# A change to a kernel

A Trainium2 kernel in raw Bass. Each change is traced through the code before it is run; then its result is given, and at the end why.

## The inputs

The reference program's inputs, by name, type and shape:

~~~text
x: float32 [16, 128, 128]
cond_1024: float32 [16, 128]
L0_cond_Wx: float32 [128, 512]
L0_cond_Wh: float32 [128, 512]
L0_cond_b: float32 [512]
L0_attn_W_theta: float32 [32, 128]
L0_attn_W_phi: float32 [32, 128]
L0_attn_W_g: float32 [128, 128]
L0_cond2_Wx: float32 [128, 512]
L0_cond2_Wh: float32 [128, 512]
L0_cond2_b: float32 [512]
L0_ffn_W1: float32 [128, 512]
L0_ffn_b1: float32 [512]
L0_ffn_W2: float32 [512, 128]
L0_ffn_b2: float32 [128]
~~~

## The kernel

This version passes the check below. Parts that the changes do not touch are left out, as marked.

~~~python
import math
from contextlib import ExitStack
import concourse.bass as bass
from concourse import mybir
def build(nc, x, cond, l1_wx, l1_wh, l1_b, w_theta, w_phi, w_g,
          l2_wx, l2_wh, l2_b, f_w1, f_b1, f_w2, f_b2, out):
    f32 = mybir.dt.float32
    bf16 = mybir.dt.bfloat16
    f16 = mybir.dt.float16
    ALU = mybir.AluOpType
    ACT = mybir.ActivationFunctionType
    NB, T, D = x.shape
    H = D
    LAT = w_theta.shape[0]
    P = 128
    CH = P // NB
    NCH = T // CH
    ITER = NCH // 2
    STEPS = 2 * CH
    NJ = f_w1.shape[1] // P
    WARM1 = [0, 0, 0, 0, 1, 3, 1, 3]
    WARM2 = [1, 1, 0, 1, 1, 1, 1, 1]
    GI, GF, GO, GG = range(4)
    GATES = [GF, GG, GI, GO]
    GINNER = [GG, GI]
    SC_OUT = 1.0 / math.sqrt(D)
    Z_UNIT = 2.0 ** 10
# ... lines 28 to 31 left out
    with ctx:
        def sb(name, shape, dt=f32):
            return ctx.enter_context(nc.sbuf_tensor(name, shape, dt))
# ... lines 35 to 39 left out
        xT = sb("xT", [P, NCH + 1, P])
# ... lines 41 to 44 left out
        ones = sb("ones", [P, P])
        wx = [sb(f"wx{n}", [P, 4 * H]) for n in (1, 2)]
        wh = [sb(f"wh{n}", [P, 4 * H]) for n in (1, 2)]
        bias = [sb(f"bias{n}", [P, 4 * H]) for n in (1, 2)]
# ... lines 49 to 54 stand in the diff
        w_inv = sb("w_inv", [P, 1])
        units = sb("units", [P, 2])
        exponent = sb("exponent", [P, 1], i32)
        scale = [sb(f"scale{n}", [P, 4]) for n in (1, 2)]
        unit_fill = [sb(f"unit_fill{n}", [P, NB]) for n in (1, 2)]
        ogate_h = sb("ogate_h", [P, NB])
        wh_parts = [sb(f"wh_parts{n}", [P, 2, 4 * H], f16) for n in (1, 2)]
        wh_rest = sb("wh_rest", [P, 4 * H])
        whf = [sb(f"whf{n}", [P, H]) for n in (1, 2)]
        wtp = sb("wtp", [P, 2, D])
        wg_rows = sb("wg_rows", [P, D])
        proj = sb("proj", [P, 2, D])
        w1 = sb("w1", [P, NJ * P])
# ... lines 68 to 70 left out
        fgate = sb("fgate", [P, NB])
        ogate = sb("ogate", [P, NB])
        scan = sb("scan", [P, 98])
        h_hi = sb("h_hi", [P, STEPS, NB], f16)
        h_lo = sb("h_lo", [P, STEPS, NB], f16)
# ... lines 76 to 79 left out
        ring = sb("ring", [P, STEPS, NB])
        hist = sb("hist", [P, NCH, P])
        rows = sb("rows", [P, 2, 2 * D])
        rows_t = sb("rows_t", [P, NB, 2 * D])
        rows0 = sb("rows0", [P, D])
        proj_at = sb("proj_at", [P, D])
        queries = sb("queries", [P, 2 * P])
        batch_of = sb("batch_of", [NB, P])
        same_batch = sb("same_batch", [P, 2 * P])
        scores = sb("scores", [P, 2 * P])
        p_batch = sb("p_batch", [P, NB, D])
        relu = sb("relu", [P, NJ, P])
        y_sb = sb("y_sb", [P, 2, D])
        gibank = [ps("gibank0"), ps("gibank1")]
        fobank = [ps("fobank0"), ps("fobank1")]
        cell = ps("cell")
        bankU, bankV, bankY = ps("bankU"), ps("bankV"), ps("bankY")
        c_scan, tanhc = cell[:, 0:3 * NB], cell[:, 3 * NB:4 * NB]
        c_psum = c_scan.rearrange("p (b k) -> p b k", k=3)[:, :, 2]
        scan_mul, scan_add = scan[:, 0:3 * NB], scan[:, 3 * NB + 1:6 * NB + 1]
        gi_slots = scan[:, 2:6 * NB + 2].rearrange("p (g b k) -> p g b k", g=2, k=3)[:, :, :, 0]
        fc_slots = scan_add.rearrange("p (b k) -> p b k", k=3)[:, :, 2]
        ident_ready = sem("ident_ready")
        weights2_loaded = sem("weights2_loaded")
        cond_loaded = sem("cond_loaded")
        rows_loaded = [sem("rows_loaded0"), sem("rows_loaded1")]
        x_transposed = sem("x_transposed")
        xT_kept = sem("xT_kept")
        cond_transposed = sem("cond_transposed")
        wtp_cleared = sem("wtp_cleared")
        bias1_cleared = sem("bias1_cleared")
        attn_w_loaded = sem("attn_w_loaded")
        proj_ready = sem("proj_ready")
        consts_ready = sem("consts_ready")
        scan_set = sem("scan_set")
        wx_ready = sem("wx_ready")
        wh_ready = sem("wh_ready")
        bias_ready = sem("bias_ready")
        wx1_loaded = sem("wx1_loaded")
        wh1_loaded = sem("wh1_loaded")
        bias1_loaded = sem("bias1_loaded")
        bias2_cleared = sem("bias2_cleared")
        set2_ready = sem("set2_ready")
        h0_kept = sem("h0_kept")
        rows_kept = sem("rows_kept")
        f_ready = [sem("f_ready1"), sem("f_ready2")]
        gi_ready = [sem("gi_ready1"), sem("gi_ready2")]
        o_ready = [sem("o_ready1"), sem("o_ready2")]
# ... lines 128 to 131 left out
        scale_made = [sem("scale_made1"), sem("scale_made2")]
        top_ready = [sem("top_ready1"), sem("top_ready2")]
        wh2_loaded = sem("wh2_loaded")
# ... lines 135 to 141 left out
        parts_ready = [sem("parts_ready1"), sem("parts_ready2")]
# ... lines 143 to 148 left out
        batch_ready = sem("batch_ready")
# ... lines 150 to 168 left out
        def gate_cols(g):
            return slice(g * H, (g + 1) * H)
# ... lines 171 to 173 left out
            return scale[layer][:, 0:1]
        def w_unit(layer):
            return scale[layer][:, 1:2]
        def h_back(layer):
# ... lines 178 to 198 stand in the diff
        def at(eng, value):
            return value if isinstance(value, int) else eng.snap(value)
# ... lines 201 to 209 stand in the diff
            def move_rows(c, slot):
                sp.wait_ge(rows_kept, c + 3)
                sp.dma_start(rows_t[c * CH:(c + 1) * CH, :, :], rows[:, slot, :]).then_inc(rows_moved[slot], 16)
            for c in range(NCH):
                if c < NCH - 1:
                    sp.wait_ge(x_transposed, c + 1)
                    sp.dma_start(x_rows[:, c % 2, :], x_ctb[min(c + 2, NCH - 1)]).then_inc(rows_loaded[c % 2], 16)
# ... lines 217 to 219 left out
            sp.sem_inc(y_stored[0], 16)
            sp.sem_inc(y_stored[1], 32)
            for slot in range(2):
                sp.sem_inc(xres_loaded[slot], 16)
                sp.sem_inc(xin_loaded[slot], 16)
            sp.wait_ge(x2_done, NB // 4)
            def bring(i, half):
                c = i * 2 + half
                sp.wait_ge(y_ready, c)
                sp.dma_start(xres[:, half:half + 1, :], x2T[:, bass.ds(c, 1), :]).then_inc(xres_loaded[half], 16)
                sp.wait_ge(x2_projected, c)
                sp.dma_start(xin[:, 1 - half:2 - half, :], x2T[:, bass.ds(c + 1, 1), :]
                             ).then_inc(xin_loaded[1 - half], 16)
            def store(c, slot, count):
                sp.wait_ge(y_copied, count + 1)
                sp.dma_start(out_tb[c], y_sb[:, slot, :]).then_inc(y_stored[slot], 16)
            sp.dma_start(xres[:, 1, :], x2T[:, 1, :]).then_inc(xres_loaded[1], 16)
            store(0, 0, 2)
            with sp.Fori(1, ITER) as i:
                bring(i, 0)
                c1 = sp.snap(i * 2 - 1)
                sp.wait_ge(y_copied, c1 + 3)
                sp.dma_start(out_tb[bass.ds(c1, 1)].rearrange("o t b d -> (o t) b d"), y_sb[:, 1, :]
                             ).then_inc(y_stored[1], 16)
                bring(i, 1)
                c2 = sp.snap(i * 2)
                sp.wait_ge(y_copied, c2 + 3)
                sp.dma_start(out_tb[bass.ds(c2, 1)].rearrange("o t b d -> (o t) b d"), y_sb[:, 0, :]
                             ).then_inc(y_stored[0], 16)
# ... lines 249 to 255 stand in the diff
            pool.wait_ge(ident_ready, 1)
            nc.gpsimd.affine_select(out=ident[:], in_=ident[:], compare_op=ALU.not_equal, fill=1.0, base=0,
                                    pattern=[[-1, P]], channel_multiplier=1).then_inc(ident_ready, 1)
            nc.gpsimd.memset(wtp[:], 0.0).then_inc(wtp_cleared, 1)
# ... lines 260 to 263 left out
            nc.gpsimd.memset(bias[1][:], 0.0).then_inc(bias2_cleared, 1)
            pool.wait_ge(bias2_cleared, 1)
            pool.dma_start(bias[1][0:1, :], l2_b.unsqueeze(0)).then_inc(weights2_loaded, 16)
            pool.dma_start(wx[1][:], l2_wx).then_inc(weights2_loaded, 16)
            pool.dma_start(wh[1][:], l2_wh).then_inc(wh2_loaded, 16)
            pool.dma_start(w1[:], f_w1).then_inc(weights2_loaded, 16)
            pool.dma_start(w2[:], f_w2.rearrange("(j p) d -> p j d", p=P)).then_inc(weights2_loaded, 16)
            pool.dma_start(b1[:], f_b1.rearrange("(j p) -> p j", p=P),
# ... lines 272 to 290 stand in the diff
        def _(pe):
            def gate_out(p, g):
                if g in (GF, GO):
                    c0 = P * (g == GO)
                    return fobank[p][:, c0:c0 + P]
                return gibank[p][:, 0:2 * P].rearrange("p (t g b) -> p t g b", g=2, b=NB)[:, :, GINNER.index(g), :]
            def step_out(p, t, g):
                if g in (GF, GO):
                    c0 = P * (g == GO) + NB * t
                    return fobank[p][:, c0:c0 + NB]
                c0 = (2 * t + GINNER.index(g)) * NB
                return gibank[p][:, c0:c0 + NB]
            def moving(tile, g):
                return tile if g in (GF, GO) else tile.rearrange("p (t b) -> p t b", b=NB)
            def bias_gate(layer, p, g):
                return nc.tensor.matmul(gate_out(p, g), bias[layer][:, gate_cols(g)],
                                        moving(ones[:, :], g),
                                        start=g in (GF, GG), stop=False, skip_group_check=True)
            def project_gate(layer, p, g, tile):
                return nc.tensor.matmul(gate_out(p, g), wx[layer][:, gate_cols(g)], moving(tile, g),
                                        start=False, stop=False, skip_group_check=True)
            def keep_warm(bank, n):
                for _ in range(n):
                    nc.tensor.matmul(bank[:, :], warm_w[:], warm_x[:], start=True, stop=True)
            def initial(layer, g):
                return nc.tensor.matmul(step_out(0, 0, g), wh[layer][:, gate_cols(g)], h0[:], start=False,
                                        stop=True, skip_group_check=True)
            def add_zeros(n):
# ... lines 319 to 328 stand in the diff
                        for part in range(2):
                            last = nc.tensor.matmul(step_out(p, t, g), wh_parts[layer][:, part, gate_cols(g)],
                                                    h[:, (s - 1) % STEPS, :],
                                                    start=False, stop=True, skip_group_check=True)
                    return last
                pe.wait_ge(h_ready[layer], count)
                nc.tensor.matmul(step_out(p, t, GF), whf[layer][:], ring[:, (s - 1) % STEPS, :],
                                 start=False, stop=True, skip_group_check=True).then_inc(f_ready[layer], 1)
                pe.wait_ge(hi_ready[layer], count)
                passes(h_hi, [GG, GI])
# ... lines 339 to 380 stand in the diff
            nc.tensor.transpose(bankY[:, P:2 * P], wg_rows[:], ident[:]).then_inc(proj_ready, 1)
            pe.wait_ge(ring_cleared, 2)
            def row_products(half, bank):
                nc.tensor.matmul(bank[:, 0:2 * D], ring[:, CH * half:CH * half + CH, :].rearrange("p t b -> p (t b)"),
                                 proj[:].rearrange("p a n -> p (a n)"), start=True, stop=True).then_inc(rows_ready, 1)
            def score_products(c0, keys, q0, n):
                return nc.tensor.matmul(bankY[:, 2 * P + c0:2 * P + c0 + n], keys, queries[:, q0:q0 + n],
                                        start=True, stop=True)
# ... lines 389 to 399 stand in the diff
                    for g in (GATES[0:1], GATES[1:])[t]:
                        bias_gate(0, 1 - p, g)
                if t == 2:
                    pe.wait_ge(xT_kept, i * 2 + (p + 2))
                    nc.tensor.matmul(bankU[:, 0:2 * P], proj_at[:], first_two, start=True, stop=True
                                     ).then_inc(queries_ready, 1)
                if t == 4:
                    pe.wait_ge(queries_kept, i * 2 + (p + 1))
                    pe.wait_ge(rows_kept, i * 2 + (p + 2))
                    score_products(0, ring[:, CH * (1 - p):CH * (2 - p), :].rearrange("p t b -> p (t b)"), 0, 2 * P
                                   ).then_inc(scores_ready, 1)
                if t in (2, 3):
                    rhs = xT[:, bass.ds(i * 2 + (p + 1), 1), :].rearrange("p c n -> p (c n)")
                    for g in (GATES[0:1], GATES[1:])[t - 2]:
                        project_gate(0, 1 - p, g, rhs)
# ... lines 415 to 431 stand in the diff
                    beside1(i, s)
            pe.wait_ge(set2_ready, SET2)
            for g in GATES:
                bias_gate(1, 0, g)
# ... lines 436 to 438 left out
            row_products(1, bankU)
            for g in GATES:
                initial(1, g)
            pe.wait_ge(scores_kept, NCH + 1)
            pe.wait_ge(rows_kept, NCH + 2)
            early_attention(rows[:, 0, D:2 * D], 0, 0, P).then_inc(early_attn_ready, 1)
            pe.wait_ge(x2_first, 1)
            project_gate(1, 0, GF, x2T[:, 0, :]).then_inc(f_ready[1], 1)
            project_gate(1, 0, GG, x2T[:, 0, :])
            project_gate(1, 0, GI, x2T[:, 0, :]).then_inc(gi_ready[1], 1)
            pe.wait_ge(f_done[1], 1)
            project_gate(1, 0, GO, x2T[:, 0, :]).then_inc(o_ready[1], 1)
            pe.sem_inc(x2_projected, 1)
            pe.wait_ge(parts_ready[1], PARTS[1])
            def outer_pair(q):
                if q >= 2:
                    pe.wait_ge(p_kept, q - 1)
                for k in range(2):
                    last = nc.tensor.matmul(OUTER_BANKS[q % len(OUTER_BANKS)][:, P * k:P * k + P],
                                            rows_t[:, 2 * q + k, 0:D], rows_t[:, 2 * q + k, D:2 * D],
                                            start=True, stop=True)
                last.then_inc(outer_ready, 1)
            hist_b = hist[:, 2:NCH, :].rearrange("p c (t b) -> p b (c t)", b=NB)
            LATE = T - STEPS
            def attend_quad(q):
# ... lines 464 to 466 left out
                elif q == 1:
                    pe.wait_ge(p_kept, NB // 2)
                for k in range(4):
                    last = nc.tensor.matmul((bankV, bankY)[q % 2][:, LATE * k:LATE * k + LATE],
                                            p_batch[:, 4 * q + k, :],
                                            hist_b[:, 4 * q + k, :], start=True, stop=True)
                last.then_inc(late_attn_ready, 1)
            def ffn_up(half, j, bank=bankU):
                return nc.tensor.matmul(bank[:, P * j:P * j + P],
                                        w1[:, j * P:j * P + P],
                                        ring[:, CH * half:CH * half + CH, :].rearrange("p t b -> p (t b)"),
                                        start=True, stop=True)
            def ffn_down(j):
                return nc.tensor.matmul(bankY[:, 0:D], relu[:, j, :], w2[:, j, :], start=False, stop=(j == NJ - 1))
            def residual(x2):
                return nc.tensor.matmul(bankY[:, 0:D], x2, ident[:], start=True, stop=False)
            for s in range(STEPS):
                if s > 0:
                    step(1, s, s, filler=0)
                if s == 0:
                    nc.tensor.matmul(bankU[:, 0:D], hist[:, 0, :], proj[:, 1, :], start=True, stop=True
# ... lines 488 to 490 left out
                if s == 1:
                    for g in GATES:
                        bias_gate(1, 1, g)
                if s == 2:
# ... lines 495 to 498 left out
                    keep_warm(bankU, 1)
# ... lines 500 to 507 left out
                if s in (4, 5, 6, 7):
                    last = project_gate(1, 1, GATES[s - 4], x2T[:, 1, :])
                if s == 7:
                    last.then_inc(x2_projected, 1)
                if s in (7, 8, 9, 10):
                    attend_quad(s - 7)
                if s in (8, 9, 10, 11):
                    bias_gate(1, 0, GATES[s - 8])
                if s == 11:
                    for j in range(NJ):
                        last = ffn_up(0, j)
                    last.then_inc(hidden_ready, 2)
                if s == 12:
                    pe.wait_ge(x2_done, NB // 4)
                    residual(x2T[:, 0, :])
                    for g in GATES:
                        last = project_gate(1, 0, g, x2T[:, 2, :])
                    last.then_inc(x2_projected, 1)
# ... lines 526 to 533 left out
                if s >= 13:
                    keep_warm(bankV, 1 + 2 * (s == 15))
            with pe.Fori(1, ITER) as i:
                for s in range(STEPS):
                    p, t = s // CH, s % CH
                    step(1, s, i * STEPS + s)
# ... lines 540 to 543 left out
                    if t == 1:
                        for j in range(2, 4):
                            last = ffn_up(1 - p, j)
                        last.then_inc(hidden_ready, 1)
# ... lines 548 to 561 left out
                    if t in (2, 3, 6, 7):
                        g = {2: GF, 3: GG, 6: GI, 7: GO}[t]
                        bias_gate(1, 1 - p, g)
                        last = project_gate(1, 1 - p, g, xin[:, 1 - p, :])
                    if t == 7:
                        last.then_inc(x2_projected, 1)
                    keep_warm(bankV, WARM2[t])
# ... lines 569 to 574 left out
            for j in range(NJ):
# ... lines 576 to 579 left out
                last = ffn_down(j)
            last.then_inc(y_ready, 1)
        @block.scalar
        def _(act):
            act.dma_start(wh[0][:], l1_wh).then_inc(wh1_loaded, 16)
            act.dma_start(wx[0][:], l1_wx).then_inc(wx1_loaded, 16)
            act.wait_ge(ident_ready, 2)
            nc.scalar.activation(warm[:], ident[:, 0:1], ACT.Sigmoid)
# ... lines 588 to 608 stand in the diff
                                     ACT.Tanh, scale=0.5 / Z_UNIT).then_inc(scan_inputs[layer], 1)
                act.wait_ge(o_ready[layer], n1)
                nc.scalar.activation(ogate[:], fobank[p][:, P + NB * t:P + NB * t + NB],
                                     ACT.Sigmoid, scale=1.0 / Z_UNIT).then_inc(o_done[layer], 1)
                act.wait_ge(c_ready[layer], n1)
                nc.scalar.activation(tanhc, c_psum, ACT.Tanh,
                                     scale=0.5).then_inc(h_inputs[layer], 1)
            def keep_rows(slot, i, c, bank=bankY):
                act.wait_ge(rows_moved[slot], i * 16 + 16)
                act.wait_ge(rows_ready, c + 1)
                nc.scalar.copy(rows[:, slot, :], bank[:, 0:2 * D]).then_inc(rows_kept, 1)
            def beside1(i, s):
                p, t = s // CH, s % CH
                if t == 1:
                    c = at(act, i * 2 + (p + 1))
                    act.wait_ge(x_transposed, i * 2 + (p + 2))
                    nc.scalar.mul(xT[:, bass.ds(c, 1), :].rearrange("p c n -> p (c n)"),
                                  bankU[:, 0:P], Z_UNIT).then_inc(xT_kept, 1)
                if t == 2:
                    keep_rows(p, i, i * 2 + p)
                if t == 3:
# ... lines 630 to 639 stand in the diff
                    beside1(i, s)
            keep_rows(0, ITER, NCH, bankU)
            for s in range(STEPS):
                step(1, s, s)
                if s == 0:
                    act.wait_ge(rows0_ready, 1)
                    nc.scalar.copy(rows0[:], bankU[:, 0:D]).then_inc(rows0_kept, 1)
# ... lines 647 to 651 left out
            with act.Fori(1, ITER) as i:
                for s in range(STEPS):
                    step(1, s, i * STEPS + s)
            for j in (1, 3):
                act.wait_ge(hidden_ready, NCH + 1 + j)
                nc.scalar.activation(relu[:, j, :], UP_BANKS[j][:, P * j:P * j + P], ACT.Relu,
# ... lines 658 to 666 stand in the diff
            nc.vector.memset(hist[:, 0:2, :], 0.0).then_inc(ring_cleared, 1)
            nc.vector.memset(units[:, 0:1], 0.5 * W_LOW * 2.0 ** 5).then_inc(units_set, 1)
            nc.vector.memset(units[:, 1:2], 0.5 * W_LOW * 2.0 ** -5).then_inc(units_set, 1)
            nc.vector.memset(exponent[:], EXPONENT).then_inc(units_set, 1)
            dve.wait_ge(ident_ready, 2)
            nc.vector.tensor_copy(batch_of[:].rearrange("p (t b) -> p t b", b=NB),
                                  ident[0:NB, 0:NB].unsqueeze(1).broadcast_to([NB, CH, NB])).then_inc(batch_ready, 1)
            nc.vector.memset(scan[:], 1.0).then_inc(scan_set, 1)
# ... lines 675 to 727 stand in the diff
                                        op=ALU.mult).then_inc(scan_inputs[layer], 1)
                dve.wait_ge(scan_inputs[layer], n * 2 + 2)
                nc.vector.tensor_tensor_scan(out=c_scan, data0=scan_mul, data1=scan_add, initial=0.0,
                                             op0=ALU.mult, op1=ALU.add).then_inc(c_ready[layer], 1)
# ... lines 732 to 737 stand in the diff
                nc.vector.tensor_tensor(out=h_hi[:, s, :], in0=tanhc, in1=ogate_h[:],
                                        op=ALU.mult).then_inc(hi_ready[layer], 1)
# ... lines 740 to 745 stand in the diff
            def early_x2(c):
                dve.wait_ge(early_attn_ready, c + 1)
                nc.vector.scalar_tensor_tensor(out=x2T[:, c, :], in0=xT[:, c, :], scalar=1.0 / Z_UNIT,
                                               in1=bankV[:, P * c:P * c + P], op0=ALU.mult, op1=ALU.add
                                               ).then_inc(x2_first, 1)
            def beside1(i, s):
                p, t = s // CH, s % CH
                if t == 5:
                    dve.wait_ge(scores_ready, i * 2 + (p + 1))
                    keep_scores(2 * P)
                if t == CH - 1:
                    c = at(dve, i * 2 + p)
# ... lines 758 to 772 stand in the diff
                    beside1(i, s)
            dve.wait_ge(scores_ready, NCH + 1)
            keep_scores(P)
# ... lines 776 to 782 stand in the diff
                                               in0=late(xT)[:, 4 * q:4 * q + 4], scalar=1.0 / Z_UNIT,
                                               in1=(bankV, bankY)[q % 2][:, 0:4 * (T - STEPS)].rearrange(
                                                   "p (b c t) -> p b c t", b=4, t=CH),
                                               op0=ALU.mult, op1=ALU.add).then_inc(x2_done, 1)
            def late(tile):
                return tile[:, 2:NCH, :].rearrange("p c (t b) -> p b c t", b=NB)
            dve.sem_inc(y_copied, 2)
            dve.sem_inc(relu_done, 4)
            def relu_block(j, bank=bankU):
                nc.vector.tensor_scalar(relu[:, j, :], bank[:, P * j:P * j + P],
                                        b1[:, j:j + 1], 0.0, ALU.add, ALU.max).then_inc(relu_done, 1)
            for s in range(STEPS):
                step(1, s, s)
# ... lines 796 to 809 left out
                if s == 15:
                    dve.wait_ge(y_stored[0], 16)
                    dve.wait_ge(y_ready, 2)
                    nc.vector.tensor_tensor(out=y_sb[:, 0, :], in0=bankY[:, 0:D], in1=b2[:],
                                            op=ALU.add).then_inc(y_copied, 1)
            with dve.Fori(1, ITER) as i:
                for s in range(STEPS):
                    p, t = s // CH, s % CH
                    step(1, s, i * STEPS + s)
# ... lines 819 to 826 left out
                    if t == 6:
                        dve.wait_ge(y_stored[1 - p], i * 16 + 16)
                        dve.wait_ge(y_ready, c + 1)
                        nc.vector.tensor_tensor(out=y_sb[:, 1 - p, :], in0=bankY[:, 0:D], in1=b2[:],
# ... lines 831 to 836 left out
            nc.vector.tensor_tensor(out=y_sb[:, 1, :], in0=bankY[:, 0:D], in1=b2[:], op=ALU.add).then_inc(y_copied, 1)
# ... lines 838 to 855 left out
~~~

## The check

Each version is built for the chip and then run in the instruction-level simulator with its race detector on. The run must end, and the outputs must be finite and agree with the reference within bounds. A version can fail by a data race, a semaphore race, a deadlock, NaN or inf, wrong values, a read of memory that it has not written, or a refusal by the build. The simulator fills memory that was never written with NaN and refuses most reads of bytes that still belong to an earlier tile.

## Change 1, to the kernel above

~~~diff
--- before.py
+++ after.py
@@ -49,6 +49,7 @@
         cond_rows = sb("cond_rows", [NB, H])
         h0 = sb("h0", [P, NB])
         w_most = [sb(f"w_most{n}", [P, 1]) for n in (1, 2)]
+        w_halves = sb("w_halves", [P, 2])
         w_diag = sb("w_diag", [P, P])
         w_top = sb("w_top", [P, 1])
         w_pow = sb("w_pow", [P, 1])
@@ -178,21 +179,15 @@
             return scale[layer][:, 2:3]
         def pair_back(layer):
             return scale[layer][:, 3:4]
-        def split_wh(eng, e, layer):
-            done, w, parts = parts_ready[layer], wh[layer], wh_parts[layer]
-            e.tensor_scalar(whf[layer][:], w[:, gate_cols(GF)], w_unit(layer), None, ALU.mult).then_inc(done, 1)
-            e.tensor_scalar(parts[:, 0, :], w[:], w_unit(layer), None, ALU.mult).then_inc(done, 1)
-            if layer == 0:
-                eng.wait_ge(done, 2)
-                e.scalar_tensor_tensor(out=parts[:, 1, :], in0=w[:], scalar=w_unit(layer), in1=parts[:, 0, :],
-                                       op0=ALU.mult, op1=ALU.subtract).then_inc(done, 1)
-            else:
-                e.tensor_scalar(wh_rest[:], w[:], w_unit(layer), None, ALU.mult).then_inc(done, 1)
-                eng.wait_ge(done, 3)
-                e.tensor_tensor(out=parts[:, 1, :], in0=wh_rest[:], in1=parts[:, 0, :],
-                                op=ALU.subtract).then_inc(done, 1)
-        PARTS = [3, 4]
+        def part(layer, which, g):
+            return wh_parts[layer][:, which, gate_cols(g)]
+        def rest_of_first(g):
+            nc.vector.scalar_tensor_tensor(out=part(0, 1, g), in0=wh[0][:, gate_cols(g)], scalar=w_unit(0),
+                                           in1=part(0, 0, g), op0=ALU.mult, op1=ALU.subtract
+                                           ).then_inc(parts_ready[0], 1)
+        PARTS = [2 + 3, 3 + 2]
         SCALED = 10
+        SET2 = 1 + 2 + 1 + 1 + 1
         def clear_c(layer):
             nc.vector.memset(c_psum, 0.0).then_inc(c_cleared, 1)
             nc.vector.wait_ge(c_cleared, layer + 1)
@@ -201,9 +196,9 @@
         @block.sync
         def _(sp):
             sp.dma_start(x_rows[:, 0, :], x_ctb[0]).then_inc(rows_loaded[0], 16)
+            sp.dma_start(cond_rows[:], cond).then_inc(cond_loaded, 16)
             sp.wait_ge(bias1_cleared, 1)
             sp.dma_start(bias[0][0:1, :], l1_b.unsqueeze(0)).then_inc(bias1_loaded, 16)
-            sp.dma_start(cond_rows[:], cond).then_inc(cond_loaded, 16)
             sp.dma_start(x_rows[:, 1, :], x_ctb[1]).then_inc(rows_loaded[1], 16)
             sp.sem_inc(rows_moved[0], 32)
             sp.sem_inc(rows_moved[1], 16)
@@ -249,7 +244,6 @@
             store(NCH - 1, 1, NCH + 1)
             for slot in range(2):
                 sp.wait_ge(y_stored[slot], 16 * (NCH // 2 + 1 + slot))
-        SET2 = 1 + 2 + 1 + 1 + 1
         @block.gpsimd
         def _(pool):
             nc.gpsimd.memset(ident[:], 0.0).then_inc(ident_ready, 1)
@@ -272,19 +266,6 @@
                            allow_slow_non_contiguous=True).then_inc(weights2_loaded, 16)
             pool.dma_start(b2[:], f_b2.unsqueeze(0).broadcast_to([P, D])).then_inc(weights2_loaded, 16)
             nc.gpsimd.memset(x2T[:, NCH, :], 0.0).then_inc(set2_ready, 1)
-            pool.wait_ge(weights2_loaded, 96)
-            nc.gpsimd.tensor_scalar(wx[1][:, 0:3 * H], wx[1][:, 0:3 * H], Z_UNIT, None, ALU.mult).then_inc(set2_ready, 1)
-            nc.gpsimd.tensor_scalar(wx[1][:, gate_cols(GG)], wx[1][:, gate_cols(GG)], 2.0 * Z_UNIT, None,
-                                    ALU.mult).then_inc(set2_ready, 1)
-            nc.gpsimd.tensor_scalar(bias[1][:, gate_cols(GG)], bias[1][:, gate_cols(GG)], 2.0, None,
-                                    ALU.mult).then_inc(set2_ready, 1)
-            pool.wait_ge(scale_made[1], 1)
-            nc.gpsimd.tensor_scalar(wh[1][:, gate_cols(GG)], wh[1][:, gate_cols(GG)], 2.0, None,
-                                    ALU.mult).then_inc(set2_ready, 1)
-            pool.wait_ge(scale_made[1], SCALED)
-            nc.gpsimd.tensor_scalar(w1[:], w1[:], h_back(1), None, ALU.mult).then_inc(set2_ready, 1)
-            pool.wait_ge(set2_ready, SET2)
-            split_wh(pool, nc.gpsimd, 1)
         OUTER_BANKS = [bankU, bankY]
         UP_BANKS = [bankU, cell, gibank[0], fobank[0]]
         @block.tensor
@@ -319,10 +300,10 @@
                 for _ in range(n):
                     nc.tensor.matmul(bankV[:, :], zeros[:, 0:P], warm_x[:], start=False, stop=True,
                                      skip_group_check=True)
-            def top_product(layer, out):
-                pe.wait_ge(scale_made[layer], 2)
+            def top_product(layer, out, made=2):
+                pe.wait_ge(scale_made[layer], made)
                 nc.tensor.matmul(out, ones[:], w_diag[:], start=True, stop=True).then_inc(top_ready[layer], 1)
-            def step(layer, s, count, filler=1):
+            def step(layer, s, count, filler=1, o_parts=None):
                 p, t = s // CH, s % CH
                 def passes(h, gs):
                     for g in gs:
@@ -339,42 +320,46 @@
                 pe.wait_ge(lo_ready[layer], count)
                 passes(h_lo, [GG, GI]).then_inc(gi_ready[layer], 1)
                 add_zeros(filler)
+                if o_parts:
+                    pe.wait_ge(parts_ready[layer], o_parts)
                 pe.wait_ge(f_done[layer], count + 1)
                 passes(h_hi, [GO])
                 passes(h_lo, [GO]).then_inc(o_ready[layer], 1)
             first_two = hist[:, 0:2, :].rearrange("p c n -> p (c n)")
             pe.wait_ge(consts_ready, 1)
-            keep_warm(bankV, 4)
-            pe.wait_ge(consts_ready, 2)
+            keep_warm(bankV, 6)
             pe.wait_ge(ident_ready, 2)
             pe.wait_ge(rows_loaded[0], 16)
             nc.tensor.transpose(bankU[:, 0:P], x_rows[:, 0, :], ident[:]).then_inc(x_transposed, 1)
-            pe.wait_ge(batch_ready, 1)
-            nc.tensor.matmul(bankY[:, P:2 * P], batch_of[:], batch_of[:], start=True, stop=True)
-            keep_warm(bankV, 1)
             pe.wait_ge(cond_loaded, 16)
             nc.tensor.transpose(bankY[:, 0:NB], cond_rows[:], ident[0:NB, 0:NB]).then_inc(cond_transposed, 1)
-            keep_warm(bankV, 2)
+            pe.wait_ge(batch_ready, 1)
+            nc.tensor.matmul(bankY[:, 3 * P:4 * P], batch_of[:], batch_of[:], start=True, stop=True
+                             ).then_inc(cond_transposed, 1)
+            pe.wait_ge(consts_ready, 2)
+            pe.wait_ge(bias1_loaded, 16)
+            bias_gate(0, 0, GF)
+            pe.wait_ge(wh1_loaded, 16)
+            pe.wait_ge(h0_kept, 1)
+            initial(0, GF)
+            pe.wait_ge(bias_ready, 1)
+            bias_gate(0, 0, GG)
+            top_product(0, gibank[1][:, 0:P])
+            pe.wait_ge(xT_kept, 1)
+            pe.wait_ge(wx1_loaded, 16)
+            project_gate(0, 0, GF, xT[:, 0, :]).then_inc(f_ready[0], 1)
+            bias_gate(0, 0, GI)
+            initial(0, GI)
+            project_gate(0, 0, GI, xT[:, 0, :])
+            pe.wait_ge(wh_ready, 1)
+            initial(0, GG)
+            pe.wait_ge(wx_ready, 1)
+            project_gate(0, 0, GG, xT[:, 0, :]).then_inc(gi_ready[0], 1)
             nc.tensor.matmul(bankV[:, :], zeros[:, 0:P], warm_x[:], start=True, stop=True, skip_group_check=True)
-            pe.wait_ge(bias_ready, 1)
-            for g in GATES[0:3]:
-                bias_gate(0, 0, g)
-                if g == GF:
-                    pe.wait_ge(xT_kept, 1)
-                    pe.wait_ge(wx_ready, 1)
-                project_gate(0, 0, g, xT[:, 0, :])
-                if g == GF:
-                    pe.wait_ge(h0_kept, 1)
-                    pe.wait_ge(wh_ready, 1)
-                last = initial(0, g)
-                if g == GF:
-                    last.then_inc(f_ready[0], 1)
-                    top_product(0, gibank[1][:, 0:P])
-            last.then_inc(gi_ready[0], 1)
             pe.wait_ge(f_done[0], 1)
             bias_gate(0, 0, GO)
-            project_gate(0, 0, GO, xT[:, 0, :])
-            initial(0, GO).then_inc(o_ready[0], 1)
+            initial(0, GO)
+            project_gate(0, 0, GO, xT[:, 0, :]).then_inc(o_ready[0], 1)
             pe.wait_ge(attn_w_loaded, 48)
             nc.tensor.matmul(bankY[:, 0:P], wtp[:, 1, :], wtp[:, 0, :], start=True, stop=True)
             nc.tensor.matmul(bankY[:, 2 * P:3 * P], wtp[:, 0, :], wtp[:, 1, :], start=True, stop=True)
@@ -389,11 +374,15 @@
             def early_attention(values, c0, q0, n):
                 return nc.tensor.matmul(bankV[:, q0:q0 + n], values, scores[:, c0:c0 + n],
                                         start=False, stop=True, skip_group_check=True)
-            def beside1(i, s):
+            def beside1(i, s, first=False):
                 p, t = s // CH, s % CH
                 if t == 0:
                     pe.wait_ge(rows_loaded[1 - p], i * 16 + 16 * (p + 1))
                     nc.tensor.transpose(bankU[:, 0:P], x_rows[:, 1 - p, :], ident[:]).then_inc(x_transposed, 1)
+                if s == 2 and first:
+                    pe.wait_ge(rows_kept, 1)
+                    row_products(1, bankY)
+                if t == 0 and not (first and s == 0):
                     pe.wait_ge(rows_kept, i * 2 + (p + 1))
                     row_products(1 - p, bankY)
                 if t in (0, 1):
@@ -415,17 +404,17 @@
                 if t == 6:
                     pe.wait_ge(scores_kept, i * 2 + (p + 1))
                     early_attention(rows[:, p, D:2 * D], 0, 0, 2 * P)
+                if s == 5 and first:
+                    pe.wait_ge(scale_made[1], 5)
                 keep_warm(bankU, WARM1[t])
             for s in range(STEPS):
+                if s == 1:
+                    pe.wait_ge(parts_ready[0], 4)
                 if s > 0:
-                    if s == 1:
-                        pe.wait_ge(parts_ready[0], PARTS[0])
-                    step(0, s, s)
-                if s == 13:
-                    pe.wait_ge(scale_made[1], 3)
-                beside1(0, s)
-                if s == 12:
-                    top_product(1, bankU[:, 2 * P:3 * P])
+                    step(0, s, s, o_parts=PARTS[0] if s == 1 else None)
+                beside1(0, s, first=True)
+                if s == 4:
+                    top_product(1, bankU[:, 2 * P:3 * P], 4)
             with pe.Fori(1, ITER) as i:
                 for s in range(STEPS):
                     step(0, s, i * STEPS + s)
@@ -588,21 +577,50 @@
             act.wait_ge(x_transposed, 1)
             nc.scalar.mul(xT[:, 0, :], bankU[:, 0:P], Z_UNIT).then_inc(xT_kept, 1)
             act.wait_ge(cond_transposed, 1)
-            nc.scalar.mul(h0[:], bankY[:, 0:NB], Z_UNIT)
+            nc.scalar.mul(h0[:], bankY[:, 0:NB], Z_UNIT).then_inc(h0_kept, 1)
+            act.wait_ge(cond_transposed, 2)
             nc.scalar.copy(same_batch[:].rearrange("p (c n) -> p c n", c=2),
-                           bankY[:, P:2 * P].unsqueeze(1).broadcast_to([P, 2, P])).then_inc(h0_kept, 1)
-            def keep_proj():
-                act.wait_ge(proj_ready, 1)
-                act.wait_ge(scale_made[0], SCALED)
-                nc.scalar.mul(proj[:, 0, :], bankY[:, 0:P], pair_back(0))
-                nc.scalar.mul(proj_at[:], bankY[:, 2 * P:3 * P], pair_back(0))
-                nc.scalar.mul(proj[:, 1, :], bankY[:, P:2 * P], h_back(0)).then_inc(rows_kept, 1)
-            def step(layer, s, n):
+                           bankY[:, 3 * P:4 * P].unsqueeze(1).broadcast_to([P, 2, P]))
+            def high_parts(layer):
+                nc.scalar.mul(wh_parts[layer][:, 0, :], wh[layer][:], w_unit(layer)).then_inc(parts_ready[layer], 1)
+            def keep_proj(k):
+                if k == 0:
+                    act.wait_ge(proj_ready, 1)
+                    act.wait_ge(scale_made[0], SCALED)
+                    nc.scalar.mul(proj[:, 0, :], bankY[:, 0:P], pair_back(0))
+                    nc.scalar.mul(proj[:, 1, :], bankY[:, P:2 * P], h_back(0))
+                else:
+                    nc.scalar.mul(proj_at[:], bankY[:, 2 * P:3 * P], pair_back(0)).then_inc(rows_kept, 1)
+            def set_layer2(s):
+                if s == 4:
+                    act.wait_ge(weights2_loaded, 96)
+                    nc.scalar.mul(wx[1][:, 0:3 * H], wx[1][:, 0:3 * H], Z_UNIT).then_inc(set2_ready, 1)
+                if s == 5:
+                    nc.scalar.mul(wx[1][:, gate_cols(GG)], wx[1][:, gate_cols(GG)], 2.0 * Z_UNIT).then_inc(set2_ready, 1)
+                    nc.scalar.mul(bias[1][:, gate_cols(GG)], bias[1][:, gate_cols(GG)], 2.0).then_inc(set2_ready, 1)
+                if s == 6:
+                    act.wait_ge(scale_made[1], 2)
+                    nc.scalar.mul(wh[1][:, gate_cols(GG)], wh[1][:, gate_cols(GG)], 2.0).then_inc(set2_ready, 1)
+                if s == 12:
+                    act.wait_ge(scale_made[1], SCALED + 2)
+                    act.wait_ge(set2_ready, SET2 - 1)
+                    high_parts(1)
+                if s == 13:
+                    nc.scalar.mul(wh_rest[:], wh[1][:], w_unit(1)).then_inc(parts_ready[1], 1)
+                if s == 14:
+                    nc.scalar.mul(whf[1][:], wh[1][:, gate_cols(GF)], w_unit(1)).then_inc(parts_ready[1], 1)
+                if s == 15:
+                    nc.scalar.mul(w1[:], w1[:], h_back(1)).then_inc(set2_ready, 1)
+            def step(layer, s, n, first=False):
                 p, t = s // CH, s % CH
                 n1 = n + 1
                 act.wait_ge(f_ready[layer], n1)
                 nc.scalar.activation(fgate[:], fobank[p][:, NB * t:NB * t + NB],
                                      ACT.Sigmoid, scale=1.0 / Z_UNIT).then_inc(f_done[layer], 1)
+                if first:
+                    act.wait_ge(wh_ready, 1)
+                    act.wait_ge(scale_made[0], SCALED - 2)
+                    high_parts(0)
                 act.wait_ge(gi_ready[layer], n1)
                 nc.scalar.activation(gi_slots,
                                      gibank[p][:, 2 * NB * t:2 * NB * (t + 1)].rearrange("p (g b) -> p g b", g=2),
@@ -630,10 +648,11 @@
                     act.wait_ge(queries_ready, i * 2 + (p + 1))
                     nc.scalar.copy(queries[:], bankU[:, 0:2 * P]).then_inc(queries_kept, 1)
             for s in range(STEPS):
-                step(0, s, s)
-                if s == 0:
-                    keep_proj()
+                step(0, s, s, first=s == 0)
                 beside1(0, s)
+                if s < 2:
+                    keep_proj(s)
+                set_layer2(s)
             with act.Fori(1, ITER) as i:
                 for s in range(STEPS):
                     step(0, s, i * STEPS + s)
@@ -658,9 +677,9 @@
                                      bias=b1[:, j:j + 1]).then_inc(relu_act_done, 1)
         @block.vector
         def _(dve):
-            nc.vector.memset(bias[0][:], 0.0).then_inc(bias1_cleared, 1)
             nc.vector.memset(warm_w[:], 1.0)
             nc.vector.memset(warm_x[:], 1.0).then_inc(consts_ready, 1)
+            nc.vector.memset(bias[0][:], 0.0).then_inc(bias1_cleared, 1)
             nc.vector.memset(ones[:], Z_UNIT)
             nc.vector.memset(zeros[:], 0.0).then_inc(consts_ready, 1)
             nc.vector.memset(ring[:, CH:STEPS, :], 0.0).then_inc(ring_cleared, 1)
@@ -675,53 +694,63 @@
             dve.wait_ge(scan_set, 1)
             nc.vector.memset(scan_mul.rearrange("p (b k) -> p b k", k=3)[:, :, 0], 0.0).then_inc(scan_set, 1)
             clear_c(0)
-            def most_of(layer, loaded):
+            def most_of(out, cols, layer, loaded):
                 dve.wait_ge(loaded, 16)
-                nc.vector.tensor_reduce(w_most[layer][:], wh[layer][:], axis=mybir.AxisListType.X, op=ALU.max,
+                nc.vector.tensor_reduce(out, wh[layer][:, cols], axis=mybir.AxisListType.X, op=ALU.max,
                                         apply_absolute_value=True).then_inc(scale_made[layer], 1)
-            def spread_most(layer):
-                dve.wait_ge(scale_made[layer], 1)
+            def spread_most(layer, made):
+                dve.wait_ge(scale_made[layer], made)
                 nc.vector.tensor_scalar(w_diag[:], ident[:], w_most[layer][:], 1.0 / Z_UNIT, ALU.mult,
                                         ALU.mult).then_inc(scale_made[layer], 1)
-            def scale_from(layer, top):
+            def top_of(layer, top):
                 dve.wait_ge(top_ready[layer], 1)
                 nc.vector.tensor_reduce(w_top[:], top, axis=mybir.AxisListType.X, op=ALU.max
                                         ).then_inc(scale_made[layer], 1)
-                dve.wait_ge(scale_made[layer], 3)
+            def power_of(layer, made):
+                dve.wait_ge(scale_made[layer], made)
                 nc.vector.tensor_tensor(out=w_pow[:].bitcast(i32), in0=w_top[:].bitcast(i32), in1=exponent[:],
                                         op=ALU.bitwise_and).then_inc(scale_made[layer], 1)
-                dve.wait_ge(scale_made[layer], 4)
+                dve.wait_ge(scale_made[layer], made + 1)
                 nc.vector.tensor_scalar(w_pow[:], w_pow[:], W_LOW, W_HIGH, ALU.max, ALU.min
                                         ).then_inc(scale_made[layer], 1)
-                dve.wait_ge(scale_made[layer], 5)
+            def inverse_of(layer, made):
+                dve.wait_ge(scale_made[layer], made)
                 nc.vector.tensor_tensor(out=w_inv[:].bitcast(i32), in0=w_pow[:].bitcast(i32), in1=exponent[:],
                                         op=ALU.bitwise_xor).then_inc(scale_made[layer], 1)
+            def units_of(layer, made):
                 nc.vector.tensor_scalar(scale[layer][:, 0:1], w_pow[:], 2.0 ** 5 / W_LOW, None,
                                         ALU.mult).then_inc(scale_made[layer], 1)
-                dve.wait_ge(scale_made[layer], 7)
+                dve.wait_ge(scale_made[layer], made + 1)
                 nc.vector.tensor_scalar(scale[layer][:, 1:3], units[:], w_inv[:], None,
                                         ALU.mult).then_inc(scale_made[layer], 1)
+            def fills_of(layer, made):
+                dve.wait_ge(scale_made[layer], made)
                 nc.vector.tensor_scalar(unit_fill[layer][:], ones[:, 0:NB], h_unit(layer), 1.0 / Z_UNIT,
                                         ALU.mult, ALU.mult).then_inc(scale_made[layer], 1)
-                dve.wait_ge(scale_made[layer], SCALED - 1)
                 nc.vector.tensor_scalar(scale[layer][:, 3:4], h_back(layer), h_back(layer), SC_OUT,
                                         ALU.mult, ALU.mult).then_inc(scale_made[layer], 1)
             dve.wait_ge(units_set, 3)
             dve.wait_ge(bias1_loaded, 16)
             nc.vector.tensor_scalar(bias[0][:, gate_cols(GG)], bias[0][:, gate_cols(GG)], 2.0, None,
                                     ALU.mult).then_inc(bias_ready, 1)
-            most_of(0, wh1_loaded)
-            spread_most(0)
+            most_of(w_most[0][:], slice(0, 4 * H), 0, wh1_loaded)
+            spread_most(0, 1)
             nc.vector.tensor_scalar(wh[0][:, gate_cols(GG)], wh[0][:, gate_cols(GG)], 2.0, None,
                                     ALU.mult).then_inc(wh_ready, 1)
             dve.wait_ge(wx1_loaded, 16)
             nc.vector.tensor_scalar(wx[0][:, gate_cols(GG)], wx[0][:, gate_cols(GG)], 2.0, None,
                                     ALU.mult).then_inc(wx_ready, 1)
-            scale_from(0, gibank[1][:, 0:P])
-            dve.wait_ge(scale_made[0], SCALED)
+            top_of(0, gibank[1][:, 0:P])
+            power_of(0, 3)
+            inverse_of(0, 5)
+            units_of(0, 6)
+            fills_of(0, 8)
+            nc.vector.tensor_scalar(whf[0][:], wh[0][:, gate_cols(GF)], w_unit(0), None,
+                                    ALU.mult).then_inc(parts_ready[0], 1)
+            dve.wait_ge(parts_ready[0], 2)
             dve.wait_ge(wh_ready, 1)
-            split_wh(dve, nc.vector, 0)
-            def step(layer, s, n):
+            rest_of_first(GG)
+            def step(layer, s, n, first=False):
                 n1 = n + 1
                 dve.wait_ge(f_done[layer], n1)
                 nc.vector.tensor_tensor(out=fc_slots, in0=fgate[:], in1=c_psum,
@@ -732,6 +761,8 @@
                 dve.wait_ge(o_done[layer], n1)
                 nc.vector.tensor_tensor(out=ogate_h[:], in0=ogate[:], in1=unit_fill[layer][:],
                                         op=ALU.mult).then_inc(h_inputs[layer], 1)
+                if first:
+                    rest_of_first(GI)
                 dve.wait_ge(h_inputs[layer], n * 2 + 2)
                 nc.vector.tensor_tensor(out=ring[:, s, :], in0=tanhc, in1=ogate_h[:],
                                         op=ALU.mult).then_inc(h_ready[layer], 1)
@@ -740,6 +771,8 @@
                 dve.wait_ge(hi_ready[layer], n1)
                 nc.vector.tensor_tensor(out=h_lo[:, s, :], in0=ring[:, s, :], in1=h_hi[:, s, :],
                                         op=ALU.subtract).then_inc(lo_ready[layer], 1)
+                if first:
+                    rest_of_first(GO)
             def keep_scores(n):
                 nc.vector.tensor_tensor(out=scores[:, 0:n], in0=bankY[:, 2 * P:2 * P + n], in1=same_batch[:, 0:n],
                                         op=ALU.mult).then_inc(scores_kept, 1)
@@ -758,15 +791,36 @@
                     nc.vector.tensor_copy(hist[:, bass.ds(c, 1), :].rearrange("p c n -> p (c n)"),
                                           ring[:, CH * p:CH * p + CH, :].rearrange("p t b -> p (t b)")
                                           ).then_inc(hist_done, 1)
+            def rest_of_second(cols):
+                dve.wait_ge(parts_ready[1], 2)
+                nc.vector.tensor_tensor(out=wh_parts[1][:, 1, cols], in0=wh_rest[:, cols], in1=wh_parts[1][:, 0, cols],
+                                        op=ALU.subtract).then_inc(parts_ready[1], 1)
             for s in range(STEPS):
-                step(0, s, s)
+                step(0, s, s, first=s == 0)
                 beside1(0, s)
+                if s == 1:
+                    most_of(w_halves[:, 0:1], slice(0, 2 * H), 1, wh2_loaded)
+                if s == 2:
+                    most_of(w_halves[:, 1:2], slice(2 * H, 4 * H), 1, wh2_loaded)
+                if s == 3:
+                    dve.wait_ge(scale_made[1], 2)
+                    nc.vector.tensor_reduce(w_most[1][:], w_halves[:], axis=mybir.AxisListType.X, op=ALU.max
+                                            ).then_inc(scale_made[1], 1)
+                    spread_most(1, 3)
+                if s == 4:
+                    top_of(1, bankU[:, 2 * P:3 * P])
+                if s == 6:
+                    power_of(1, 5)
+                if s == 7:
+                    inverse_of(1, 7)
                 if s == 8:
-                    most_of(1, wh2_loaded)
+                    units_of(1, 8)
                 if s == 9:
-                    spread_most(1)
-                if s == 12:
-                    scale_from(1, bankU[:, 2 * P:3 * P])
+                    fills_of(1, 10)
+                if s == 14:
+                    rest_of_second(slice(0, H))
+                if s == 15:
+                    rest_of_second(slice(2 * H, 4 * H))
             with dve.Fori(1, ITER) as i:
                 for s in range(STEPS):
                     step(0, s, i * STEPS + s)
@@ -776,7 +830,7 @@
             dve.wait_ge(lo_ready[0], T)
             clear_c(1)
             early_x2(0)
-            dve.wait_ge(set2_ready, SET2)
+            dve.wait_ge(scale_made[1], SCALED + 2)
             def late_x2(q):
                 dve.wait_ge(late_attn_ready, q + 1)
                 nc.vector.scalar_tensor_tensor(out=late(x2T)[:, 4 * q:4 * q + 4],
~~~

### Trace

1. The diff, hunk by hunk.
 - New `w_halves` [P, 2].
 - `split_wh` goes. `part`, `rest_of_first`, `PARTS = [2 + 3, 3 + 2]` and an earlier `SET2` (6) come.
 - Sync: the `cond_rows` load moves ahead of the wait on `bias1_cleared`.
 - Pool: the layer-2 scaling and the split are removed.
 - PE: `top_product` gets `made`, `step` gets `o_parts`, and the start-up is reordered over bankU, bankY, gibank[0], gibank[1], fobank[0] and bankV. The batch product moves to `bankY[:, 3 * P:4 * P]` and gains an increment of `cond_transposed`.
 - PE `beside1`: the first `row_products` moves to s = 2, a wait is added at s = 5, and `top_product(1, ...)` moves to s = 4.
 - ACT: `h0` and `same_batch` get separate waits. `high_parts`, `keep_proj(k)` and `set_layer2` are added.
 - DVE: memset order changes, the scale chain is split into pieces, the three `rest_of_first` calls stand before and in step 0, and `rest_of_second` is spread over steps 14 and 15.

2. Do the layer-1 scale counts add up? `scale_made[0]` goes: reduce 1, spread 2, `top_of` 3, `power_of` 4 and 5, `inverse_of` 6, `units_of` 7 and 8, `fills_of` 9 and 10. The waits are 1, 3, 4, 5, 7 and 8, each for the value just made. ACT waits `SCALED - 2` = 8, and the eighth increment is the write of `scale[0][:, 1:3]`, which holds `w_unit(0)`. The total of 10 matches `SCALED`.

3. Layer-2 counts: halves 1 and 2, joined maximum 3, spread 4, top 5, power 6 and 7, inverse 8, units 9 and 10, fills 11 and 12. PE waits 4 before reading `w_diag`. ACT waits 2 before doubling `wh[1]`, after both reductions have read it, and 12 (`SCALED + 2`) before `high_parts(1)`. `w_halves` is written in both columns before the wait for 2 and the reduction over it.

4. `parts_ready[0]`: `high_parts(0)` on ACT and `whf[0]` on DVE make 2, and DVE waits for 2 before any `rest_of_first`. GG, GI and GO follow on DVE, giving 3, 4 and 5. PE waits 4 before step 1 and 5 before the GO passes. Could 4 be met without GI? VectorE is strict FIFO and GO is issued after GI, so it cannot. Part 1 of the GF columns is never written, but `passes` is called only with GG, GI and GO, so it is not read.

5. `parts_ready[1]`: ACT gives high part 1, `wh_rest` 2, `whf[1]` 3. DVE waits for 2 and then adds two. `slice(0, H)` is GI and `slice(2 * H, 4 * H)` is GO and GG. The total is 5 = `PARTS[1]`. `set2_ready`: the Pool memset 1, s = 4 one, s = 5 two, s = 6 one, which is 5 = `SET2 - 1` at s = 12. `w1` at s = 15 makes 6.

6. Is there a cycle at start-up? DVE waits for `high_parts(0)`. ACT reaches it after `f_ready[0]`. PE gives that after `top_product`, which needs `scale_made[0]` = 2, and after `xT_kept`. DVE makes 2 before it waits on anything from step 0, and ACT makes `xT_kept` early. ACT's own wait for 8 needs `top_ready[0]`, issued by PE before `f_ready`. The chain has no loop.

7. Do the early projections read half-scaled weights? `initial(0, GF)` and `initial(0, GI)` run before `wh_ready`, but DVE doubles only the GG columns. `initial(0, GG)` follows `pe.wait_ge(wh_ready, 1)`. `wx` GG follows `wx_ready`, and `bias_gate(0, 0, GG)` follows `bias_ready`. In gibank[0] the GG bias, with start, precedes the GI matmuls without it. `ones` is covered by `consts_ready` 2.

8. `proj_at` is now written at ACT s = 1, with the `rows_kept` increment. PE's `row_products(1, bankY)` at s = 2 waits for it, and the query product follows on the same queue. Ring half 1 is still the cleared half (CH = 8). ACT's `keep_rows` at s = 2 waits for `rows_ready` 1. Scores at s = 4 wait for `rows_kept` 2, which ACT gives in s = 2.

9. bankU at s = 4 and 5: `top_product(1, bankU[:, 2 * P:3 * P], 4)` comes after `queries_kept`. DVE reads it in `top_of`. PE's next bankU write, `keep_warm(bankU, 3)` at s = 5, follows `pe.wait_ge(scale_made[1], 5)`, so that bank is handed over properly.

10. bankY at start-up. PE issues `nc.tensor.transpose(bankY[:, 0:NB], ...).then_inc(cond_transposed, 1)`, then `pe.wait_ge(batch_ready, 1)`, then a matmul into `bankY[:, 3 * P:4 * P]`. ACT issues `act.wait_ge(cond_transposed, 1)` and then `nc.scalar.mul(h0[:], bankY[:, 0:NB], Z_UNIT)`. Does anything order this read with the second matmul? `batch_ready` comes from DVE after `ident_ready` and knows nothing of ACT. PE's wait on `h0_kept` stands only after that matmul, before `initial(0, GF)`. ACT's wait for 2 stands after the read.

11. Do disjoint columns save it? The Trainium skill's PSUM page says TensorE writing and ScalarE reading one bank in the same partitions at once collide, even at disjoint columns, with nothing arbitrating. 512 fp32 columns make one 2 KiB bank, so columns 0 to NB-1 and 384 to 511 share it. Both accesses cover all 128 partitions, so different quadrants do not help.

12. Before the change, the batch matmul stood ahead of the transpose, and `cond_transposed` came after both, so ACT's two reads followed all PE writes. The kept code guards the same hazard: scores into columns from 2P of bankY wait on `rows_kept` although they read no `rows`, and GO waits on `f_done` before entering the bank of GF. The new pair has no such line.

13. How likely is the overlap? `batch_of` depends only on `ident` and DVE memsets, while the transpose waits on DMA loads. `batch_ready` is therefore plausibly already up, and PE proceeds to the matmul just as ACT starts its read. The next bankY writes, after `f_done[0]`, are ordered behind both ACT reads by ACT's FIFO.

14. Weighing. Counts, weights and the wait graph close, so neither a deadlock nor wrong values are indicated. The one open place is met at start-up, before step 0: an unordered ScalarE read and TensorE write in bankY. The forecast is that the run is refused for a PSUM bank conflict there. What remains uncertain is whether the detector counts accesses by bank rather than by bytes.

Verdict before the run: it fails with a data race (chance of passing: 24 in 100).

### Result

The version failed with a data race.

~~~text
PsumBankConflict: PSUM bank conflict (core 0): Activation READ(bankY) and the earlier PE WRITE(bankY) both use PSUM bank 7, partitions 0-31, and nothing orders them: the earlier instruction is PE instruction #9 and engine Activation is only synchronized with PE instructions through #8.
Prior Instruction I-227 :  PE Matmult wait:S[batch_ready]>=1 out=[dt.float32@bankY_set+384:[[512, 128], [1, 128]]] in=[dt.float32@batch_of_set:[[128, 16], [1, 128]], dt.float32@batch_of_set:[[128, 16], [1, 128]]] start_tensor_calc=True stop_tensor_calc=True tile_size=(32, 128) tile_position=(0, 0)  update:S[cond_transposed]++1
Current Instruction I-1789 : ACT Activation wait:S[cond_transposed]>=1 out=[dt.float32@h0_set:[[16, 128], [1, 16]]] in=[dt.float32@bankY_set:[[512, 128], [1, 16]], 0, 1024, 0] func=ActivationFunctionType.Identity  update:S[h0_kept]++1
~~~

## Trying a fix

Step 10 found it: PE instruction #9, I-227, writes `bankY_set+384` in bank 7, while ACT's I-1789 reads `h0`'s source after `cond_transposed` >= 1, which orders PE only through #8. The read must wait for count 2, supplied by the batch product itself.

~~~diff
--- before.py
+++ after.py
@@ -577,7 +577,6 @@
             act.wait_ge(x_transposed, 1)
             nc.scalar.mul(xT[:, 0, :], bankU[:, 0:P], Z_UNIT).then_inc(xT_kept, 1)
-            act.wait_ge(cond_transposed, 1)
+            act.wait_ge(cond_transposed, 2)
             nc.scalar.mul(h0[:], bankY[:, 0:NB], Z_UNIT).then_inc(h0_kept, 1)
-            act.wait_ge(cond_transposed, 2)
             nc.scalar.copy(same_batch[:].rearrange("p (c n) -> p c n", c=2),
                            bankY[:, 3 * P:4 * P].unsqueeze(1).broadcast_to([P, 2, P]))
~~~

Count 2 puts both `bankY` reads after both PE writes, and the next write of that bank stands behind `f_done[0]`, which follows both reads on ACT. PE reaches its second increment before it waits on `h0_kept`, so no cycle forms. The other bank handovers and counts traced close as well. The risk is a second fault hidden behind this start-up stop, in the split scale chain or in left-out lines. Chance of passing: 84 in 100.

The patched version passed the check.

The pass confirms that count 2 supplies the missing order, and no second fault showed; the version was not run on a chip. The patch cures the fault but gives up the separate waits: `h0` can no longer be read before the batch product. A PE wait on `h0_kept` ahead of that product would order the pair too and keep the early read; it was not tried.

## Why change 1 failed

The rule comes from the message and from the Trainium skill's PSUM page: two engines in one bank and quadrant at once raise PSUM_COLLISION even at disjoint columns, and colliding reads mostly return wrong data. Before the change the batch matmul preceded the transpose, so one `cond_transposed` followed both. A chip run is harmed whenever the two overlap; no chip run is shown (not run).

The trace in hindsight. Steps 10 and 11 decided it, and both hold. Step 13's "plausibly already up" was a guess about timing, and the message does not need it: it objects to the missing order. Step 14's doubt, whether the detector counts "by bank rather than by bytes", is settled for this pair: their columns are disjoint, and the message still refuses them. The scale, parts and set-2 counts of steps 2 to 5 recount correctly, and the patched version leaves all of them unchanged and passes.

To carry over. When PSUM work is reordered or one semaphore signal over it is split in two, check for each reader released by the first signal whether a later TensorE write enters the same bank and quadrant with no wait, direct or through other engines, that orders it after that reader; disjoint columns do not separate them. The same holds for any two accesses by two different engines among TensorE, ScalarE and VectorE.
